# Finer-grained waits before the attention score matmuls, and a different order of two VectorE steps at the end of each strip

A Trainium2 kernel in raw Bass, reviewed for correctness before it was run.

## The reference

~~~python
import numpy as np
import jax
import jax.numpy as jnp
def _softmax(x, axis=-1):
    return jax.nn.softmax(x, axis=axis)
def _gelu(x):
    return jax.nn.gelu(x, approximate=True)
def _silu(x):
    return jax.nn.silu(x)
def _sigmoid(x):
    return jax.nn.sigmoid(x)
def _layernorm(x, axis=-1, eps=1e-5):
    m = jnp.mean(x, axis=axis, keepdims=True)
    v = jnp.var(x, axis=axis, keepdims=True)
    return (x - m) / jnp.sqrt(v + eps)
def _scatter_add(tgt, idx, src, axis=0):
    return tgt.at[idx].add(src)
def _segment_sum(src, seg, n):
    return jax.ops.segment_sum(src, seg, n)
kernel_name = 'mk_conv_preact_d1_conv_nchw256_f5c960'
def setup_inputs(seed: int = 0):
    np.random.seed(seed)
    _w = jnp.asarray
    def _rec_inputs():
        import jax
        import jax.numpy as jnp
        _gk = jax.random.key(seed)
        x = -0.0003482 + 1 * jax.random.normal(jax.random.fold_in(_gk, 1), (8, 256, 96, 96), jnp.float32)
        return x
    x = _rec_inputs()
    def _L0_conv_setup():
        import jax, jax.numpy as jnp
        import numpy as np
        NUM_HEADS = 8
        DIM_HEAD_QK = 32
        DIM_HEAD_V = 32
        BLOCK = 8
        HALO = 3
        WIN = BLOCK + 2 * HALO
        SCALE = DIM_HEAD_QK ** (-0.5)
        def rel_logits_1d(q, rel_k, permute_mask):
            N, H, W, d = q.shape
            rel_size = rel_k.shape[0]
            win = (rel_size + 1) // 2
            x = jnp.einsum('nhwd,rd->nhwr', q, rel_k)
            x = x.reshape(N * H, W, rel_size)
            x = jnp.pad(x, ((0, 0), (0, 0), (0, 1))).reshape(N * H, -1)
            x = jnp.pad(x, ((0, 0), (0, rel_size - W)))
            x = x.reshape(N * H, W + 1, rel_size)[:, :W, win - 1:]
            x = jnp.broadcast_to(x.reshape(N, H, 1, W, win), (N, H, win, W, win))
            return jnp.transpose(x, permute_mask)
        def pos_embed_rel(q, height_rel, width_rel):
            BH, NB, HW, d = q.shape
            qb = q.reshape(-1, BLOCK, BLOCK, d)
            rel_w = rel_logits_1d(qb, width_rel, (0, 1, 3, 2, 4))
            rel_h = rel_logits_1d(jnp.swapaxes(qb, 1, 2), height_rel, (0, 3, 1, 4, 2))
            return (rel_h + rel_w).reshape(BH, NB, HW, WIN * WIN)
        key = jax.random.key(seed)
        k1, k2, k3, k4, k5 = jax.random.split(key, 5)
        dim = 256
        std = dim ** (-0.5)
        x = jax.random.normal(k1, (8, 256, 96, 96), dtype=jnp.float32)
        q_weight = jax.random.normal(k2, (256, 256), dtype=jnp.float32) * std
        kv_weight = jax.random.normal(k3, (512, 256), dtype=jnp.float32) * std
        height_rel = jax.random.normal(k4, (2 * WIN - 1, DIM_HEAD_QK), dtype=jnp.float32) * SCALE
        width_rel = jax.random.normal(k5, (2 * WIN - 1, DIM_HEAD_QK), dtype=jnp.float32) * SCALE
        return {'x': x, 'q_weight': q_weight, 'kv_weight': kv_weight, 'height_rel': height_rel, 'width_rel': width_rel}
    _L0_conv_all = _L0_conv_setup()
    _L0_conv_in = {k: v for k, v in _L0_conv_all.items() if k in ('q_weight', 'kv_weight', 'height_rel', 'width_rel', )}
    del _L0_conv_all
    return {
        "x": x,
        "L0_conv_q_weight": _L0_conv_in["q_weight"],
        "L0_conv_kv_weight": _L0_conv_in["kv_weight"],
        "L0_conv_height_rel": _L0_conv_in["height_rel"],
        "L0_conv_width_rel": _L0_conv_in["width_rel"],
    }
def reference(x, L0_conv_q_weight, L0_conv_kv_weight, L0_conv_height_rel, L0_conv_width_rel):
    import jax
    import jax.numpy as jnp
    def _L0_conv_ref(x, q_weight, kv_weight, height_rel, width_rel):
        import jax, jax.numpy as jnp
        import numpy as np
        NUM_HEADS = 8
        DIM_HEAD_QK = 32
        DIM_HEAD_V = 32
        BLOCK = 8
        HALO = 3
        WIN = BLOCK + 2 * HALO
        SCALE = DIM_HEAD_QK ** (-0.5)
        def rel_logits_1d(q, rel_k, permute_mask):
            N, H, W, d = q.shape
            rel_size = rel_k.shape[0]
            win = (rel_size + 1) // 2
            x = jnp.einsum('nhwd,rd->nhwr', q, rel_k)
            x = x.reshape(N * H, W, rel_size)
            x = jnp.pad(x, ((0, 0), (0, 0), (0, 1))).reshape(N * H, -1)
            x = jnp.pad(x, ((0, 0), (0, rel_size - W)))
            x = x.reshape(N * H, W + 1, rel_size)[:, :W, win - 1:]
            x = jnp.broadcast_to(x.reshape(N, H, 1, W, win), (N, H, win, W, win))
            return jnp.transpose(x, permute_mask)
        def pos_embed_rel(q, height_rel, width_rel):
            BH, NB, HW, d = q.shape
            qb = q.reshape(-1, BLOCK, BLOCK, d)
            rel_w = rel_logits_1d(qb, width_rel, (0, 1, 3, 2, 4))
            rel_h = rel_logits_1d(jnp.swapaxes(qb, 1, 2), height_rel, (0, 3, 1, 4, 2))
            return (rel_h + rel_w).reshape(BH, NB, HW, WIN * WIN)
        B, C, H, W = x.shape
        nhb, nwb = (H // BLOCK, W // BLOCK)
        nb = nhb * nwb
        q = jnp.einsum('bchw,oc->bohw', x, q_weight)
        q = q.reshape(B * NUM_HEADS, DIM_HEAD_QK, nhb, BLOCK, nwb, BLOCK)
        q = jnp.transpose(q, (0, 1, 3, 5, 2, 4)).reshape(B * NUM_HEADS, DIM_HEAD_QK, BLOCK * BLOCK, nb)
        q = jnp.swapaxes(q, 1, 3)
        kv = jnp.einsum('bchw,oc->bohw', x, kv_weight)
        kv = jnp.pad(kv, ((0, 0), (0, 0), (HALO, HALO), (HALO, HALO)))
        h_idx = jnp.arange(nhb)[:, None] * BLOCK + jnp.arange(WIN)[None, :]
        w_idx = jnp.arange(nwb)[:, None] * BLOCK + jnp.arange(WIN)[None, :]
        kv = kv[:, :, h_idx, :][:, :, :, :, w_idx]
        kv = jnp.transpose(kv, (0, 1, 2, 4, 3, 5)).reshape(B * NUM_HEADS, DIM_HEAD_QK + DIM_HEAD_V, nb, WIN * WIN)
        kv = jnp.transpose(kv, (0, 2, 3, 1))
        k, v = (kv[..., :DIM_HEAD_QK], kv[..., DIM_HEAD_QK:])
        attn = jnp.einsum('bnqd,bnkd->bnqk', q, k) * SCALE
        attn = attn + pos_embed_rel(q, height_rel, width_rel)
        attn = jax.nn.softmax(attn, axis=-1)
        out = jnp.einsum('bnqk,bnkd->bnqd', attn, v)
        out = jnp.swapaxes(out, 1, 3)
        out = out.reshape(-1, BLOCK, BLOCK, nhb, nwb)
        out = jnp.transpose(out, (0, 3, 1, 4, 2)).reshape(B, NUM_HEADS * DIM_HEAD_V, H, W)
        return out
    def _gn(v, G=32, eps=1e-5):
        B_, C_, H_, W_ = v.shape
        g = v.reshape(B_, G, C_ // G, H_, W_)
        m = jnp.mean(g, axis=(2, 3, 4), keepdims=True)
        s = jnp.var(g, axis=(2, 3, 4), keepdims=True)
        return ((g - m) / jnp.sqrt(s + eps)).reshape(v.shape)
    def _ln_c(v, eps=1e-6):
        m = jnp.mean(v, axis=1, keepdims=True)
        s = jnp.var(v, axis=1, keepdims=True)
        return (v - m) / jnp.sqrt(s + eps)
    def _ln_t(v, eps=1e-5):
        m = jnp.mean(v, axis=-1, keepdims=True)
        s = jnp.var(v, axis=-1, keepdims=True)
        return (v - m) / jnp.sqrt(s + eps)
    def _to_tokens(v):
        B_, C_, H_, W_ = v.shape
        return v.reshape(B_, C_, H_ * W_).transpose(0, 2, 1)
    def _from_tokens(t, like):
        B_, C_, H_, W_ = like.shape
        return t.transpose(0, 2, 1).reshape(B_, C_, H_, W_)
    x = x + _L0_conv_ref(_gn(x), L0_conv_q_weight, L0_conv_kv_weight, L0_conv_height_rel, L0_conv_width_rel)
    return x
_drawn_inputs = setup_inputs
def setup_inputs(seed=0):
    import zlib
    import numpy as np
    out = dict(_drawn_inputs(seed))
    spreads = {}
    factors = {}
    for name, (base, spread) in spreads.items():
        noise = np.random.default_rng([zlib.crc32(name.encode()), seed]).standard_normal(out[name].shape)
        drawn = base * np.exp(spread * noise) if base else spread * noise
        out[name] = jnp.asarray(drawn.astype(out[name].dtype))
    for name, factor in factors.items():
        out[name] = (out[name] * factor).astype(out[name].dtype)
    return out
~~~

## The kernel before

This version passed the check below.

~~~python
import numpy as np
import concourse.bass as bass
from concourse import mybir
from contextlib import ExitStack
F32 = mybir.dt.float32
F16 = mybir.dt.float16
ACT = mybir.ActivationFunctionType
ALU = mybir.AluOpType
AX = mybir.AxisListType
P = 128
IMGS, CH, SIDE = 8, 256, 96
HEADS, DH = 8, 32
BLOCK, HALO = 8, 3
WIN = BLOCK + 2 * HALO
KEYS = WIN * WIN
NQ = BLOCK * BLOCK
NB = SIDE // BLOCK
STRIPS = IMGS * NB
HALVES = CH // P
GROUPS = 2
PAIRS = 2
STEPS = GROUPS * NB
ROWS = 16
COLS = 104
VTILES = COLS // BLOCK
VITEM = [(0,), (1, 2), (3,), (4,), (5, 6), (7,), (8,), (9,), (10, 11), (12,)]
VITEMS = len(VITEM)
assert sum(VITEM, ()) == tuple(range(VTILES))
CHUNK = 6 * NQ
KCOLS = 32
TASKS = [("q", 0), ("k", 0), ("q", 1), ("k", 1), ("b", 0), ("k", 2), ("b", 1)]
NT = len(TASKS)
NEXT_HALF = NB - 2
PLAN = [[] for _ in range(STEPS)]
for _k in range(NT):
    PLAN[_k].append(("t", _k))
    PLAN[NEXT_HALF + _k].append(("t", _k))
for _v, _step in enumerate((7, 8, 9, 17, 18, 19, 20, 21, 22, 23)):
    PLAN[_step].append(("v", _v))
PROJ = sum(map(len, PLAN))
AHEAD = NT + VITEMS
VX_STEP = NT
assert PROJ == 2 * NT + VITEMS and all(len(step) == 1 for step in PLAN)
BATCH = 4
CLASSES = 2 * BLOCK
SCALE = float(DH) ** -0.5
EPS = 1e-5
NSTAT = 6
TAB = 12
def build(nc, x, wq, wk, wv, relw, relh, onehot_c, ident_c, mean8_c, out):
    ctx = ExitStack()
    with ctx:
        def sb(name, shape, dt):
            return ctx.enter_context(nc.sbuf_tensor(name, shape, dt))
        def pb(name):
            return ctx.enter_context(nc.psum_tensor(name, [P, 512], F32))
        def sem(name):
            return ctx.enter_context(nc.semaphore(name))
        xraw = sb("xraw", [P, 2, HALVES, WIN * SIDE], F32)
        xs = sb("xs", [P, 2, 2, HALVES, COLS, ROWS], F16)
        xn = sb("xn", [P, SIDE, WIN], F32)
        kmix = sb("kmix", [P, GROUPS, PAIRS, COLS, WIN], F16)
        qdiag = sb("qdiag", [P, GROUPS, 2, NB, PAIRS, 2 * NQ], F16)
        bdiag = sb("bdiag", [P, GROUPS, NB, PAIRS, 2 * NQ], F16)
        knat = sb("knat", [P, COLS // KCOLS, 2, KCOLS * WIN], F16)
        vt = sb("vt", [P, 2, 2, VTILES, CH], F16)
        qnat = sb("qnat", [P, 2, 2, CHUNK], F16)
        bnat = sb("bnat", [P, 2, 2, CHUNK], F16)
        prob = sb("prob", [P, 2, PAIRS, ROWS, ROWS], F32)
        pt = sb("pt", [P, 2, 2, 2, PAIRS, P], F16)
        negmax = sb("negmax", [P, 2, PAIRS], F32)
        sums = sb("sums", [P, 2, BATCH, PAIRS], F32)
        rinv = sb("rinv", [P, BATCH, PAIRS], F32)
        osb = sb("osb", [P, NB, GROUPS * PAIRS, DH], F32)
        ostage = sb("ostage", [P, HALVES, BLOCK, SIDE], F32)
        w_hl = sb("w_hl", [P, 3, 2, HALVES, CH], F16)
        r_hl = sb("r_hl", [P, 2, CLASSES, P], F16)
        onehot = sb("onehot", [P, KEYS], F16)
        ident = sb("ident", [P, P], F32)
        mean8 = sb("mean8", [P, P], F32)
        table = sb("table", [P, STRIPS + 2, TAB], F32)
        cur = sb("cur", [P, TAB], F32)
        bst = sb("bst", [P, HALVES, 2 * NB, 6], F32)
        mv = sb("mv", [P, HALVES, 2], F32)
        mvall = sb("mvall", [P, IMGS, HALVES, 2], F32)
        stat = sb("stat", [P, 6, IMGS * HALVES], F32)
        wraw, rraw = (vt[:, k].rearrange("p s m c -> p (s m c)").bitcast(F32)[:, 0:n]
                      for k, n in enumerate((3 * HALVES * CH, CLASSES * P)))
        wraw = wraw.rearrange("p (w c) -> p w c", w=3)
        rraw = rraw.rearrange("p (k c) -> p k c", k=CLASSES)
        scores = [pb("scores0"), pb("scores1")]
        ptps = [pb("ptps0"), pb("ptps1")]
        flat = xs[:].rearrange("p k s h c r -> p (k s h c r)").bitcast(F32)
        ROWS8 = HALVES * BLOCK * SIDE
        chunk = [xraw[:, k, :, 0:BLOCK * SIDE] for k in range(2)]
        chunk += [flat[:, ROWS8 * k:ROWS8 * k + ROWS8].rearrange("p (h c) -> p h c", h=HALVES)
                  for k in range(NSTAT - 2)]
        obank = [pb("obank0"), pb("obank1")]
        proj = [pb("proj0"), pb("proj1")]
        const_in = sem("const_in")
        rel_zero = sem("rel_zero")
        zeros_set = sem("zeros_set")
        stat_in = [sem(f"stat_in{n}") for n in range(NSTAT)]
        stat_used = sem("stat_used")
        w_scaled = sem("w_scaled")
        w_hi = sem("w_hi")
        w_lo = sem("w_lo")
        dve_step = sem("dve_step")
        pool_step = sem("pool_step")
        passed = sem("passed")
        passed_sp = sem("passed_sp")
        moments = sem("moments")
        averaged = sem("averaged")
        rooted = sem("rooted")
        table_set = sem("table_set")
        x_in = [sem("x_in0"), sem("x_in1")]
        xs_ready = sem("xs_ready")
        proj_done = sem("proj_done")
        proj_hi = sem("proj_hi")
        proj_lo = sem("proj_lo")
        moved = [sem(f"moved_{kind}{c}") for kind, c in TASKS]
        diag_done = sem("diag_done")
        s_done = sem("s_done")
        max_done = sem("max_done")
        exp_done = sem("exp_done")
        pt_done = sem("pt_done")
        pt_hi = sem("pt_hi")
        pt_lo = sem("pt_lo")
        pv_done = sem("pv_done")
        o_out = sem("o_out")
        fin_done = sem("fin_done")
        res_done = sem("res_done")
        out_sem = sem("out_sem")
        stage_in = sem("stage_in")
        MOVE = 16 * 2 * PAIRS
        N_CONST = 16 * (6 + 8)
        ZEROS = 7
        HEAD = 2
        STAT_HEAD = NSTAT
        block = ctx.enter_context(nc.Block())
        @block.sync
        def _(sp):
            for i, w in enumerate((wq, wk, wv)):
                sp.dma_start(wraw[:, i, :], w.rearrange("p h c -> p (h c)")).then_inc(const_in, 16)
            sp.dma_start(onehot[:], onehot_c).then_inc(const_in, 16)
            sp.dma_start(ident[:], ident_c).then_inc(const_in, 16)
            sp.dma_start(mean8[:], mean8_c).then_inc(const_in, 16)
            sp.wait_ge(rel_zero, 1)
            for h in range(4):
                dst = rraw[DH * h:DH * h + DH]
                sp.dma_start(dst[:, 0:BLOCK, DH * h + WIN:DH * h + 2 * WIN], relw).then_inc(const_in, 16)
                sp.dma_start(dst[:, BLOCK:CLASSES, DH * h:DH * h + WIN], relh).then_inc(const_in, 16)
            def load_rows(dst, b, n, row0, rows, done):
                sp.dma_start(dst, x[b, :, :, bass.ds(n * BLOCK + row0, rows), :]
                             .rearrange("p h r w -> p h (r w)")).then_inc(done, 16)
            with sp.Fori(0, IMGS) as b:
                for n in range(NB):
                    sp.wait_ge(stat_used, b * NB + (n + 1 - NSTAT + STAT_HEAD))
                    load_rows(chunk[n % NSTAT], b, n, HALO, BLOCK, stat_in[n % NSTAT])
            sp.wait_ge(stat_used, STRIPS + STAT_HEAD)
            def pieces(g, kind, c):
                for r in range(PAIRS):
                    own, other = slice(64 * r, 64 * r + 64), slice(64 - 64 * r, 128 - 64 * r)
                    if kind == "k":
                        c0 = HALO + KCOLS * c
                        for hl, rows in enumerate((own, other)):
                            yield (kmix[rows, g, r, c0:c0 + KCOLS, :].rearrange("p c r -> p (c r)"),
                                   knat[own, c, hl, :])
                    else:
                        diag, nat = (qdiag[:, g, 0], qnat[:, c, 0]) if kind == "q" else (bdiag[:, g], bnat[:, c, 1])
                        for i in range(2):
                            to, at = other.start + DH * i, own.start + DH * i
                            yield (diag[to:to + DH, 6 * c:6 * c + 6, r, NQ * i:NQ * i + NQ],
                                   nat[at:at + DH].rearrange("p (m q) -> p m q", q=NQ))
            def half_strip(g, numbers):
                for k, number in enumerate(numbers):
                    kind, c = TASKS[k]
                    sp.wait_ge(proj_lo, number + 1)
                    sp.sem_inc(passed_sp, 1)
                    for dst, src in pieces(g, kind, c):
                        sp.dma_start(dst, src).then_inc(moved[k], 16)
            half_strip(0, range(NT))
            order = [(s, item) for s in range(STEPS) for item in PLAN[s]]
            numbers = [n for n, (s, item) in enumerate(order) if item[0] == "t"]
            with sp.Fori(0, STRIPS // 2) as t2:
                p0 = sp.snap(t2 * (2 * PROJ) + AHEAD)
                for k in range(2):
                    half_strip(1, [p0 + (PROJ * k + n) for n in numbers[:NT]])
                    half_strip(0, [p0 + (PROJ * k + n) for n in numbers[NT:]])
        @block.gpsimd
        def _(pool):
            nc.gpsimd.memset(qdiag[:].rearrange("p g s m r q -> p (g s m r q)"), 0.0).then_inc(zeros_set, 1)
            nc.gpsimd.memset(bdiag[:].rearrange("p g m r q -> p (g m r q)"), 0.0).then_inc(zeros_set, 1)
            nc.gpsimd.memset(kmix[:].rearrange("p g s c r -> p (g s c r)"), 0.0).then_inc(zeros_set, 1)
            nc.gpsimd.memset(prob[:].rearrange("p a b c r -> p (a b c r)"), 0.0).then_inc(zeros_set, 1)
            pool.wait_ge(stat_used, STRIPS + STAT_HEAD)
            strips = xs[:].rearrange("p k s h c r -> p (k s h) c r")
            nc.gpsimd.memset(strips[:, :, 0:HALO, :], 0.0).then_inc(zeros_set, 1)
            nc.gpsimd.memset(strips[:, :, HALO + SIDE:COLS, :], 0.0).then_inc(zeros_set, 1)
            nc.gpsimd.memset(strips[:, :, HALO:HALO + SIDE, WIN:ROWS], 0.0).then_inc(zeros_set, 1)
            pool.wait_ge(zeros_set, ZEROS)
            pool.wait_ge(table_set, 1)
            def normalise(par, t, loads):
                pool.wait_ge(x_in[par], loads)
                pool.sem_inc(passed, 1)
                pool.sem_clear(pool_step)
                nc.gpsimd.tensor_copy(cur[:].unsqueeze(1), table[:, t:t + 1, :] if isinstance(t, int) else table[:, bass.ds(t, 1), :]).then_inc(pool_step, 1)
                pool.wait_ge(pool_step, 1)
                done = 1
                for h in range(HALVES):
                    raw = xraw[:, par, h, :].rearrange("p (r c) -> p c r", c=SIDE)
                    for kind, (r0, r1) in enumerate(((0, HALO), (HALO, HALO + BLOCK), (HALO + BLOCK, WIN))):
                        e = 4 * kind + 2 * h
                        nc.gpsimd.tensor_scalar(xn[:, :, r0:r1], raw[:, :, r0:r1],
                                                cur[:, e:e + 1], cur[:, e + 1:e + 2], ALU.mult, ALU.add)\
                            .then_inc(pool_step, 1)
                        done += 1
                    pool.wait_ge(pool_step, done)
                    hi = xs[:, par, 0, h, HALO:HALO + SIDE, 0:WIN]
                    lo = xs[:, par, 1, h, HALO:HALO + SIDE, 0:WIN]
                    nc.gpsimd.tensor_scalar(hi, xn[:], 1.0, None, ALU.mult).then_inc(pool_step, 1)
                    done += 1
                    pool.wait_ge(pool_step, done)
                    nc.gpsimd.tensor_tensor(lo, xn[:], hi, ALU.subtract).then_inc(pool_step, 1)
                    done += 1
                    pool.wait_ge(pool_step, done)
                pool.sem_inc(xs_ready, 1)
            def load_rows(dst, b, n, done):
                pool.dma_start(dst, x[b, :, :, bass.ds(n * BLOCK, WIN), :]
                               .rearrange("p h r w -> p h (r w)")).then_inc(done, 16)
            for k in range(2):
                load_rows(xraw[:, k], 0, k, x_in[k])
            for k in range(2):
                normalise(k, k, 16)
            def strip(k, t, b, n, next_b, next_n):
                centre = xraw[:, k, :, :].rearrange("p h (r c) -> p h r c", c=SIDE)[:, :, HALO:HALO + BLOCK, :]
                pool.dma_start(ostage[:].rearrange("p h r c -> p h (r c)"),
                               centre.rearrange("p h r c -> p h (r c)")).then_inc(stage_in, 16)
                pool.wait_ge(stage_in, t * 16 + 16)
                pool.sem_inc(passed, 1)
                pool.wait_ge(moved[NT - 1], t * (2 * MOVE) + 2 * MOVE)
                pool.sem_inc(passed, 1)
                load_rows(xraw[:, k], next_b, next_n, x_in[k])
                normalise(k, t + 2, (t - k) * 8 + 32)
                pool.wait_ge(res_done, t * 3 + (3 + HEAD))
                pool.sem_inc(passed, 1)
                pool.dma_start(out[b, :, :, bass.ds(n * BLOCK, BLOCK), :], ostage[:]).then_inc(out_sem, 16)
                pool.wait_ge(out_sem, t * 16 + 16)
                pool.sem_inc(passed, 1)
            def image(b, next_b):
                with pool.Fori(0, NB // 2 - 1) as n2:
                    for k in range(2):
                        strip(k, pool.snap(n2 * 2 + b * NB + k), b, n2 * 2 + k, b, n2 * 2 + (k + 2))
                for k in range(2):
                    t = b * NB + (NB - 2 + k)
                    strip(k, t if isinstance(t, int) else pool.snap(t), b, NB - 2 + k, next_b, k)
            with pool.Fori(0, IMGS - 1) as b:
                image(b, b + 1)
            image(IMGS - 1, 0)
        def qview(par, hl, h, c):
            c0 = HALO + 48 * c
            return xs[:, par, hl, h, c0:c0 + 48, HALO:HALO + BLOCK]
        def kview(par, hl, h, c):
            c0 = HALO + KCOLS * c
            return xs[:, par, hl, h, c0:c0 + KCOLS, 0:WIN]
        PASSES = ((0, 0), (0, 1), (1, 0))
        @block.tensor
        def _(pe):
            pe.sem_inc(pv_done, HEAD)
            pe.wait_ge(const_in, N_CONST)
            pe.wait_ge(moments, 1)
            nc.tensor.matmul(obank[0][:, 0:16], mean8[:], stat[:, 0, :], start=True, stop=True).then_inc(averaged, 1)
            pe.wait_ge(moments, 2)
            nc.tensor.matmul(obank[0][:, 16:32], mean8[:], stat[:, 1, :], start=True, stop=True).then_inc(averaged, 1)
            def bank_of(p):
                number, bank = p
                if not isinstance(number, int) or number >= 2:
                    pe.wait_ge(proj_lo, number - 1)
                return proj[bank]
            def task(k, g, par, idx):
                kind, c = TASKS[k]
                tps = bank_of(idx)
                if kind == "b":
                    first = True
                    for cls in range(CLASSES):
                        for ws, ms in PASSES:
                            src = qnat[:, c, ms, :]
                            dst = tps[:, 0:CHUNK]
                            if cls < BLOCK:
                                v, o = (a.rearrange("p (m j i) -> p m j i", i=BLOCK, j=BLOCK)[:, :, cls, :]
                                        for a in (src, dst))
                            else:
                                v, o = (a.rearrange("p (a i) -> p a i", i=BLOCK)[:, :, cls - BLOCK]
                                        for a in (src, dst))
                            mm = nc.tensor.matmul(o, r_hl[:, ws, cls, :], v, start=first,
                                                  stop=(cls == CLASSES - 1 and ws == 1), skip_group_check=True)
                            first = False
                else:
                    w = 0 if kind == "q" else 1
                    n = 0
                    for h in range(HALVES):
                        for ws, ms in PASSES:
                            if kind == "q":
                                v, cols = qview(par, ms, h, c), CHUNK
                            else:
                                v, cols = kview(par, ms, h, c), KCOLS * WIN
                            mm = nc.tensor.matmul(tps[:, 0:cols], w_hl[:, w, ws, h, P * g:P * g + P], v,
                                                  start=(n == 0), stop=(n == 5))
                            n += 1
                mm.then_inc(proj_done, 1)
            def values(item, par, idx):
                vps = bank_of(idx)
                for i, m in enumerate(VITEM[item]):
                    n = 0
                    for h in range(HALVES):
                        for ws, ms in PASSES:
                            tile = xs[:, par, ws, h, BLOCK * m:BLOCK * m + BLOCK, :].rearrange("p c r -> p (c r)")
                            mm = nc.tensor.matmul(vps[:, CH * i:CH * i + CH], tile, w_hl[:, 2, ms, h, :],
                                                  start=(n == 0), stop=(n == 5))
                            n += 1
                mm.then_inc(proj_done, 1)
            def score(s, q, half):
                g, m, buf = s // NB, s % NB, s % 2
                if q is not None:
                    pe.wait_ge(exp_done, q - 1)
                if m == 0:
                    pe.wait_ge(diag_done, half * 4)
                    for k in range(NT):
                        pe.wait_ge(moved[k], half * MOVE)
                for r in range(PAIRS):
                    o = scores[buf][:, KEYS * r:KEYS * r + KEYS]
                    keys = kmix[:, g, r, BLOCK * m:BLOCK * m + WIN, :]
                    nc.tensor.matmul(o, qdiag[:, g, 0, m, r, :], keys, start=True, stop=False)
                    nc.tensor.matmul(o, qdiag[:, g, 1, m, r, :], keys, start=False, stop=False)
                    mm = nc.tensor.matmul(o, bdiag[:, g, m, r, :], onehot[:], start=False, stop=True)
                mm.then_inc(s_done, 1)
            def turn(s, q):
                buf = s % 2
                pe.wait_ge(exp_done, q + 1)
                if not isinstance(q, int) or q >= 2:
                    pe.wait_ge(pt_lo, q - 1 + HEAD)
                for tile in range(2):
                    for r in range(PAIRS):
                        c = (tile * PAIRS + r) * P
                        keys = prob[:, buf, r, BLOCK * tile:BLOCK * tile + BLOCK, :].rearrange("p c r -> p (c r)")
                        mm = nc.tensor.transpose(ptps[buf][:, c:c + P], keys, ident[:])
                mm.then_inc(pt_done, 1)
            def weigh(s, q, par, batches, fins):
                g, m, buf = s // NB, s % NB, s % 2
                pe.wait_ge(pt_lo, q + (1 + HEAD))
                ops = obank[(s // BATCH) % 2]
                if m % BATCH == 0:
                    pe.wait_ge(o_out, batches)
                    if fins is not None:
                        pe.wait_ge(res_done, fins)
                for r in range(PAIRS):
                    o = ops[:, (m % BATCH * PAIRS + r) * 64:(m % BATCH * PAIRS + r) * 64 + 64]
                    c = 64 * (PAIRS * g + r)
                    n = 0
                    for tile in range(2):
                        for ws, ms in PASSES:
                            mm = nc.tensor.matmul(o, pt[:, buf, ws, tile, r, :],
                                                  vt[:, par, ms, m + tile, c:c + 64],
                                                  start=(n == 0), stop=(n == 5))
                            n += 1
                mm.then_inc(pv_done, 1)
            def finish(bt, batches):
                fps = obank[(bt + 3) % 2]
                pe.wait_ge(o_out, batches)
                for j in range(BATCH):
                    m = BATCH * bt + j
                    mm = nc.tensor.transpose(fps[:, P * j:P * j + P],
                                             osb[:, m, :, :].rearrange("p r d -> p (r d)"), ident[:])
                mm.then_inc(fin_done, 1)
            pe.wait_ge(zeros_set, ZEROS)
            pe.wait_ge(w_lo, 2)
            pe.wait_ge(xs_ready, 1)
            for k in range(NT):
                task(k, 0, 0, (k, k % 2))
            for m in range(VITEMS):
                values(m, 0, (NT + m, (NT + m) % 2))
            score(0, None, 1)
            score(1, None, 1)
            turn(0, 0)
            with pe.Fori(0, STRIPS // 2) as t2:
                q0 = pe.snap(t2 * (2 * STEPS))
                p0 = pe.snap(t2 * (2 * PROJ) + AHEAD)
                b0 = pe.snap(t2 * 12)
                f0 = pe.snap(t2 * 6)
                x0 = pe.snap(t2 * 2)
                g0 = pe.snap(t2 * 4)
                n = 0
                for k in range(2):
                    for s in range(STEPS):
                        q = q0 + (STEPS * k + s)
                        score((s + 2) % STEPS, q + 2, g0 + (2 * k + (2 if s + 2 == NB else 3)))
                        turn((s + 1) % STEPS, q + 1)
                        if s == 0:
                            pe.wait_ge(proj_lo, p0 + (n - 1))
                            values_ready = p0 + n
                        if s == BATCH:
                            pe.wait_ge(proj_lo, values_ready)
                        turned = {5: 1, 0: -1, 1: 0}.get(s // BATCH)
                        weigh(s, q, k, b0 + (6 * k + s // BATCH - 1 + HEAD),
                              None if turned is None else f0 + (3 * k + turned + HEAD))
                        if s == VX_STEP:
                            pe.wait_ge(xs_ready, x0 + (k + 2))
                        for what, j in PLAN[s]:
                            p = (p0 + n, (AHEAD + n) % 2)
                            if what == "v":
                                values(j, 1 - k, p)
                            elif s < NEXT_HALF:
                                task(j, 1, k, p)
                            else:
                                task(j, 0, 1 - k, p)
                            n += 1
                        if s in (16, 20):
                            bt = (s - 16) // 4
                            finish(bt, b0 + (6 * k + 4 + bt + HEAD))
                    finish(2, b0 + (6 * k + 6 + HEAD))
        @block.scalar
        def _(act):
            act.wait_ge(w_scaled, 1)
            nc.scalar.activation(w_hl[:, :, 0, :, :].rearrange("p w h c -> p w (h c)"), wraw, ACT.Copy)\
                .then_inc(w_hi, 1)
            nc.scalar.activation(r_hl[:, 0, :, :], rraw, ACT.Copy).then_inc(w_hi, 1)
            act.wait_ge(moments, 3)
            nc.scalar.activation(stat[:, 5, :], stat[:, 4, :], ACT.Sqrt).then_inc(rooted, 1)
            def task(k, p, halves):
                kind, c = TASKS[k]
                tps = proj[p[1]]
                act.wait_ge(proj_done, p[0] + 1)
                if not isinstance(halves, int):
                    act.wait_ge(moved[k], halves * MOVE)
                if kind == "k":
                    nc.scalar.activation(knat[:, c, 0, :], tps[:, 0:KCOLS * WIN], ACT.Copy).then_inc(proj_hi, 1)
                else:
                    dst = qnat if kind == "q" else bnat
                    nc.scalar.activation(dst[:, c, 0, :], tps[:, 0:CHUNK], ACT.Copy).then_inc(proj_hi, 1)
            def values(item, par, p):
                m, n = VITEM[item][0], len(VITEM[item])
                act.wait_ge(proj_done, p[0] + 1)
                nc.scalar.activation(vt[:, par, 0, m:m + n, :].rearrange("p m c -> p (m c)"),
                                     proj[p[1]][:, 0:n * CH], ACT.Copy).then_inc(proj_hi, 1)
            def expo(s, q, batches):
                buf, m = s % 2, s % NB
                act.wait_ge(max_done, q + 1)
                if not isinstance(q, int):
                    act.wait_ge(pt_done, q - 1)
                if batches is not None:
                    act.wait_ge(o_out, batches)
                for r in range(PAIRS):
                    e = nc.scalar.activation(prob[:, buf, r, 0:WIN, 0:WIN],
                                             scores[buf][:, KEYS * r:KEYS * r + KEYS]
                                             .rearrange("p (c r) -> p c r", r=WIN), ACT.Exp, bias=negmax[:, buf, r:r + 1],
                                             accum_out=sums[:, (s // BATCH) % 2, m % BATCH, r:r + 1])
                e.then_inc(exp_done, 1)
            def high(s, q):
                buf = s % 2
                act.wait_ge(pt_done, q + 1)
                if not isinstance(q, int):
                    act.wait_ge(pv_done, q - 1 + HEAD)
                nc.scalar.activation(pt[:, buf, 0, :, :, :].rearrange("p t r c -> p (t r c)"),
                                     ptps[buf][:, :], ACT.Copy).then_inc(pt_hi, 1)
            act.wait_ge(zeros_set, ZEROS)
            act.wait_ge(w_lo, 2)
            for k in range(NT):
                task(k, (k, k % 2), 0)
            for m in range(VITEMS):
                values(m, 0, (NT + m, (NT + m) % 2))
            expo(0, 0, None)
            expo(1, 1, None)
            high(0, 0)
            with act.Fori(0, STRIPS // 2) as t2:
                q0 = act.snap(t2 * (2 * STEPS))
                p0 = act.snap(t2 * (2 * PROJ) + AHEAD)
                h0 = act.snap(t2 * 4 + 1)
                b0 = act.snap(t2 * 12)
                n = 0
                for k in range(2):
                    for s in range(STEPS):
                        q = q0 + (STEPS * k + s)
                        for what, j in PLAN[s - 1] if s else ():
                            p = (p0 + n, (AHEAD + n) % 2)
                            if what == "v":
                                values(j, 1 - k, p)
                            else:
                                task(j, p, h0 + (2 * k + (s - 1 >= NEXT_HALF)))
                            n += 1
                        high((s + 1) % STEPS, q + 1)
                        new = (s + 2) % BATCH == 0
                        expo((s + 2) % STEPS, q + 2,
                             b0 + (6 * k + (s + 2) // BATCH - 1 + HEAD) if new else None)
                    for what, j in PLAN[STEPS - 1]:
                        values(j, 1 - k, (p0 + n, (AHEAD + n) % 2))
                        n += 1
        @block.vector
        def _(dve):
            own = [0]
            def settle(ins):
                own[0] += 1
                ins.then_inc(dve_step, 1)
                dve.wait_ge(dve_step, own[0])
            dve.sem_inc(stat_used, STAT_HEAD)
            for done in (pt_lo, o_out, res_done):
                dve.sem_inc(done, HEAD)
            nc.vector.memset(rraw, 0.0).then_inc(rel_zero, 1)
            dve.wait_ge(const_in, N_CONST)
            dve.wait_ge(rel_zero, 1)
            nc.vector.tensor_scalar(wraw[:, 1, :], wraw[:, 1, :], SCALE, None, ALU.mult).then_inc(w_scaled, 1)
            dve.wait_ge(w_scaled, 1)
            dve.wait_ge(w_hi, 1)
            nc.vector.tensor_tensor(w_hl[:, :, 1, :, :].rearrange("p w h c -> p w (h c)"), wraw,
                                    w_hl[:, :, 0, :, :].rearrange("p w h c -> p w (h c)"), ALU.subtract)\
                .then_inc(w_lo, 1)
            dve.wait_ge(w_hi, 2)
            nc.vector.tensor_tensor(r_hl[:, 1, :, :], rraw, r_hl[:, 0, :, :], ALU.subtract).then_inc(w_lo, 1)
            half = BLOCK * SIDE // 2
            with dve.Fori(0, IMGS) as b:
                for n in range(NB):
                    dve.wait_ge(stat_in[n % NSTAT], b * (16 * NB // NSTAT) + 16 * (n // NSTAT + 1))
                    for h in range(HALVES):
                        for c in range(2):
                            st = nc.vector.bn_stats(bst[:, h, 2 * n + c, :],
                                                    chunk[n % NSTAT][:, h, half * c:half * c + half])
                    st.then_inc(stat_used, 1)
                dve.wait_ge(stat_used, b * NB + (NB + STAT_HEAD))
                dve.sem_inc(passed, 1)
                for h in range(HALVES):
                    st = nc.vector.bn_aggr(mv[:, h, :], bst[:, h, :, :])
                st.then_inc(dve_step, 1)
                dve.wait_ge(dve_step, b * 2 + 1)
                nc.vector.tensor_copy(mvall[:, bass.ds(b, 1), :, :], mv[:].unsqueeze(1)).then_inc(dve_step, 1)
                dve.wait_ge(dve_step, b * 2 + 2)
            own[0] = 2 * IMGS
            means = mvall[:].rearrange("p b h s -> p (b h) s")[:, :, 0]
            varis = mvall[:].rearrange("p b h s -> p (b h) s")[:, :, 1]
            nc.vector.tensor_copy(stat[:, 0, :], means).then_inc(moments, 1)
            dve.wait_ge(averaged, 1)
            settle(nc.vector.tensor_copy(stat[:, 2, :], obank[0][:, 0:16]))
            settle(nc.vector.tensor_tensor(stat[:, 3, :], means, stat[:, 2, :], ALU.subtract))
            settle(nc.vector.tensor_tensor(stat[:, 3, :], stat[:, 3, :], stat[:, 3, :], ALU.mult))
            nc.vector.tensor_tensor(stat[:, 1, :], varis, stat[:, 3, :], ALU.add).then_inc(moments, 1)
            dve.wait_ge(averaged, 2)
            nc.vector.tensor_scalar(stat[:, 4, :], obank[0][:, 16:32], EPS, None, ALU.add).then_inc(moments, 1)
            dve.wait_ge(rooted, 1)
            settle(nc.vector.reciprocal(stat[:, 3, :], stat[:, 5, :]))
            settle(nc.vector.tensor_tensor(stat[:, 5, :], stat[:, 3, :], stat[:, 3, :], ALU.mult))
            settle(nc.vector.tensor_tensor(stat[:, 5, :], stat[:, 5, :], stat[:, 4, :], ALU.mult))
            settle(nc.vector.tensor_scalar(stat[:, 5, :], stat[:, 5, :], -0.5, 1.5, ALU.mult, ALU.add))
            settle(nc.vector.tensor_tensor(stat[:, 3, :], stat[:, 3, :], stat[:, 5, :], ALU.mult))
            settle(nc.vector.scalar_tensor_tensor(out=stat[:, 1, :], in0=stat[:, 2, :], scalar=-1.0,
                                                  in1=stat[:, 3, :], op0=ALU.mult, op1=ALU.mult))
            settle(nc.vector.memset(table[:].rearrange("p t e -> p (t e)"), 0.0))
            for b in range(IMGS):
                for e in range(2):
                    src = stat[:, 3 if e == 0 else 1, 2 * b:2 * b + 2]
                    for kind in range(3):
                        dst = table[:, NB * b:NB * b + NB, 4 * kind + e:4 * kind + e + 3:2]
                        first, last = (1 if kind == 0 else 0), (NB - 1 if kind == 2 else NB)
                        settle(nc.vector.tensor_copy(dst[:, first:last, :],
                                                     src.unsqueeze(1).to_broadcast([P, last - first, 2])))
            nc.vector.memset(negmax[:].rearrange("p a b -> p (a b)"), 0.0).then_inc(table_set, 1)
            dve.wait_ge(zeros_set, ZEROS)
            step0 = own[0]
            def lo_of(dst, src, hi):
                return nc.vector.tensor_tensor(dst, src, hi, ALU.subtract)
            def task(k, p):
                kind, c = TASKS[k]
                dve.wait_ge(proj_hi, p[0] + 1)
                if kind == "k":
                    lo_of(knat[:, c, 1, :], proj[p[1]][:, 0:KCOLS * WIN], knat[:, c, 0, :]).then_inc(proj_lo, 1)
                else:
                    nat = qnat if kind == "q" else bnat
                    lo_of(nat[:, c, 1, :], proj[p[1]][:, 0:CHUNK], nat[:, c, 0, :]).then_inc(proj_lo, 1)
            def diagonal(k, g, p):
                kind, c = TASKS[k]
                if kind == "q":
                    dve.wait_ge(proj_lo, p[0] + 1)
                for h in range(4):
                    d0 = DH * h
                    place = (slice(6 * c, 6 * c + 6), h // 2, slice(NQ * (h % 2), NQ * (h % 2) + NQ))
                    if kind == "q":
                        ins = nc.vector.tensor_copy(
                            qdiag[d0:d0 + DH, g, :, place[0], place[1], place[2]],
                            qnat[d0:d0 + DH, c].rearrange("p s (m q) -> p s m q", q=NQ))
                    elif kind == "b":
                        ins = nc.vector.tensor_copy(
                            bdiag[d0:d0 + DH, g, place[0], place[1], place[2]],
                            bnat[d0:d0 + DH, c, 0].rearrange("p (m q) -> p m q", q=NQ))
                if kind != "k":
                    ins.then_inc(diag_done, 1)
            def values(item, par, p):
                m, n = VITEM[item][0], len(VITEM[item])
                hi, lo = (vt[:, par, hl, m:m + n, :].rearrange("p m c -> p (m c)") for hl in range(2))
                dve.wait_ge(proj_hi, p[0] + 1)
                lo_of(lo, proj[p[1]][:, 0:n * CH], hi).then_inc(proj_lo, 1)
            def maxima(s, q):
                buf = s % 2
                dve.wait_ge(s_done, q + 1)
                nc.vector.tensor_reduce(negmax[:, buf, :],
                                        scores[buf][:, 0:PAIRS * KEYS].rearrange("p (r k) -> p r k", r=PAIRS),
                                        axis=AX.X, op=ALU.max, negate=True).then_inc(max_done, 1)
            def low(s, q):
                buf = s % 2
                dve.wait_ge(pt_hi, q + 1)
                lo_of(pt[:, buf, 1, :, :, :].rearrange("p t r c -> p (t r c)"), ptps[buf][:, :],
                      pt[:, buf, 0, :, :, :].rearrange("p t r c -> p (t r c)")).then_inc(pt_lo, 1)
            def outputs(s, q, steps):
                g, bt = s // NB, (s % NB) // BATCH
                dve.wait_ge(pv_done, q + (1 + HEAD))
                nc.vector.reciprocal(rinv[:], sums[:, (s // BATCH) % 2, :, :]).then_inc(dve_step, 1)
                dve.wait_ge(dve_step, steps + 1)
                for half_ in range(2):
                    p0 = NQ * half_
                    src = obank[(s // BATCH) % 2][p0:p0 + NQ, :].rearrange("p (m r c) -> p m r c", m=BATCH, r=PAIRS)[
                        :, :, :, DH * half_:DH * half_ + DH]
                    ins = nc.vector.tensor_tensor(
                        osb[p0:p0 + NQ, BATCH * bt:BATCH * bt + BATCH, PAIRS * g:PAIRS * g + PAIRS, :], src,
                        rinv[p0:p0 + NQ, :, :].unsqueeze(3).to_broadcast([NQ, BATCH, PAIRS, DH]), ALU.mult)
                ins.then_inc(o_out, 1)
                return steps + 1
            def residual(bt, idx, staged):
                dve.wait_ge(fin_done, idx + 1)
                if staged is not None:
                    dve.wait_ge(stage_in, staged)
                c0 = BATCH * bt * BLOCK
                for h in range(HALVES):
                    src = obank[(bt + 3) % 2][:].rearrange("p (m h j i) -> p h i m j", m=BATCH, h=HALVES, j=BLOCK)[:, h]
                    dst = ostage[:, h, :, c0:c0 + BATCH * BLOCK].rearrange("p i (m j) -> p i m j", j=BLOCK)
                    ins = nc.vector.tensor_tensor(dst, src, dst, ALU.add)
                ins.then_inc(res_done, 1)
            for k in range(NT):
                task(k, (k, k % 2))
                diagonal(k, 0, (k, k % 2))
            for m in range(VITEMS):
                values(m, 0, (NT + m, (NT + m) % 2))
            maxima(0, 0)
            maxima(1, 1)
            low(0, 0)
            per = 6
            with dve.Fori(0, STRIPS // 2) as t2:
                q0 = dve.snap(t2 * (2 * STEPS))
                p0 = dve.snap(t2 * (2 * PROJ) + AHEAD)
                d0 = dve.snap(t2 * (2 * per) + step0)
                f0 = dve.snap(t2 * 6)
                o0 = dve.snap(t2 * 32)
                n, d = 0, 0
                for k in range(2):
                    for s in range(STEPS):
                        q = q0 + (STEPS * k + s)
                        maxima((s + 2) % STEPS, q + 2)
                        for what, j in PLAN[s - 1] if s else ():
                            p = (p0 + n, (AHEAD + n) % 2)
                            if what == "v":
                                values(j, 1 - k, p)
                            else:
                                task(j, p)
                            n += 1
                        low((s + 1) % STEPS, q + 1)
                        for what, j in PLAN[s - 1] if s else ():
                            if what == "t":
                                diagonal(j, 1 if s - 1 < NEXT_HALF else 0, p)
                        if s % BATCH == BATCH - 1:
                            outputs(s, q, d0 + d)
                            d += 1
                        if s in (17, 21):
                            bt = (s - 17) // 4
                            residual(bt, f0 + (3 * k + bt), o0 + (16 * k + 16) if bt == 0 else None)
                    for what, j in PLAN[STEPS - 1]:
                        values(j, 1 - k, (p0 + n, (AHEAD + n) % 2))
                        n += 1
                    residual(2, f0 + (3 * k + 2), None)
                    assert n == PROJ * (k + 1) and d == per * (k + 1)
def kernel(x, L0_conv_q_weight, L0_conv_kv_weight, L0_conv_height_rel, L0_conv_width_rel):
    import concourse.bacc as bacc
    from concourse.bass_utils import run_bass_kernel_spmd as run
    x = np.asarray(x)
    q_w, kv_w = np.asarray(L0_conv_q_weight), np.asarray(L0_conv_kv_weight)
    h_rel, w_rel = np.asarray(L0_conv_height_rel), np.asarray(L0_conv_width_rel)
    xp = np.zeros((IMGS, P, HALVES, SIDE + 2 * HALO, SIDE), np.float32)
    xp[:, :, :, HALO:HALO + SIDE] = x.reshape(IMGS, 4, 2, DH, SIDE, SIDE).transpose(0, 1, 3, 2, 4, 5)\
        .reshape(IMGS, P, HALVES, SIDE, SIDE)
    def lay(w):
        return np.ascontiguousarray(w.reshape(CH, 4, 2, DH).transpose(1, 3, 2, 0).reshape(P, HALVES, CH))
    kv = kv_w.reshape(HEADS, 2, DH, CH)
    windows = np.arange(WIN)[None, :] + (WIN - 1) - np.arange(BLOCK)[:, None]
    arrays = {
        "x": xp,
        "wq": lay(q_w),
        "wk": lay(kv[:, 0].reshape(CH, CH)),
        "wv": lay(kv[:, 1].reshape(CH, CH)),
        "relw": np.ascontiguousarray(w_rel[windows].transpose(2, 0, 1)),
        "relh": np.ascontiguousarray(h_rel[windows].transpose(2, 0, 1)),
    }
    oh = np.zeros((4, DH, WIN, WIN), np.float16)
    for a in range(WIN):
        oh[:, a, :, a] = 1
        oh[:, WIN + a, a, :] = 1
    arrays["onehot"] = oh.reshape(P, KEYS)
    arrays["ident"] = np.eye(P, dtype=np.float32)
    arrays["mean8"] = np.kron(np.eye(P // 8), np.full((8, 8), 1 / 8)).astype(np.float32)
    nc = bacc.Bacc("TRN2", target_bir_lowering=False, num_devices=1)
    args = [nc.dram_tensor("in_" + n, a.shape, mybir.dt.from_np(a.dtype), kind="ExternalInput").ap()
            for n, a in arrays.items()]
    out = nc.dram_tensor("out_x", (IMGS, P, HALVES, SIDE, SIDE), F32, kind="ExternalOutput").ap()
    build(nc, *args, out)
    r = run(nc, [{"in_" + n: a for n, a in arrays.items()}], core_ids=[0])
    got = r.results[0]["out_x"]
    return np.ascontiguousarray(got.reshape(IMGS, 4, DH, 2, SIDE, SIDE).transpose(0, 1, 3, 2, 4, 5)
                                .reshape(IMGS, CH, SIDE, SIDE))
~~~

## The change

The score matmuls used to wait at the first block of each half strip for every projection copy of that half. The new code waits for each chunk of q, k and bias only at the first block that reads it, using a `FIRST_BLOCK` table derived from the chunk and window geometry. At the last step of a strip, VectorE now divides out the finished batch before it splits the next transposed probabilities, so that TensorE's final transposes can start earlier. The arithmetic is unchanged.

~~~diff
--- before.py
+++ after.py
@@ -132,8 +132,10 @@
         res_done = sem("res_done")
         out_sem = sem("out_sem")
         stage_in = sem("stage_in")
         MOVE = 16 * 2 * PAIRS
+        FIRST_BLOCK = {"q": (0, NB // 2), "b": (0, NB // 2),
+                       "k": [max(0, (HALO + KCOLS * c - WIN) // BLOCK + 1) if c else 0 for c in range(3)]}
         N_CONST = 16 * (6 + 8)
         ZEROS = 7
         HEAD = 2
         STAT_HEAD = NSTAT
@@ -322,12 +324,13 @@
             def score(s, q, half):
                 g, m, buf = s // NB, s % NB, s % 2
                 if q is not None:
                     pe.wait_ge(exp_done, q - 1)
-                if m == 0:
-                    pe.wait_ge(diag_done, half * 4)
-                    for k in range(NT):
+                for k, (kind, c) in enumerate(TASKS):
+                    if m == FIRST_BLOCK[kind][c]:
                         pe.wait_ge(moved[k], half * MOVE)
+                if m in FIRST_BLOCK["b"]:
+                    pe.wait_ge(diag_done, half * 4 - (1 if m == 0 else 0))
                 for r in range(PAIRS):
                     o = scores[buf][:, KEYS * r:KEYS * r + KEYS]
                     keys = kmix[:, g, r, BLOCK * m:BLOCK * m + WIN, :]
                     nc.tensor.matmul(o, qdiag[:, g, 0, m, r, :], keys, start=True, stop=False)
@@ -392,9 +395,9 @@
                 n = 0
                 for k in range(2):
                     for s in range(STEPS):
                         q = q0 + (STEPS * k + s)
-                        score((s + 2) % STEPS, q + 2, g0 + (2 * k + (2 if s + 2 == NB else 3)))
+                        score((s + 2) % STEPS, q + 2, g0 + (2 * k + (2 if NB <= s + 2 < STEPS else 3 if s + 2 >= STEPS else 1)))
                         turn((s + 1) % STEPS, q + 1)
                         if s == 0:
                             pe.wait_ge(proj_lo, p0 + (n - 1))
                             values_ready = p0 + n
@@ -656,15 +659,18 @@
                                 values(j, 1 - k, p)
                             else:
                                 task(j, p)
                             n += 1
-                        low((s + 1) % STEPS, q + 1)
+                        if s != STEPS - 1:
+                            low((s + 1) % STEPS, q + 1)
                         for what, j in PLAN[s - 1] if s else ():
                             if what == "t":
                                 diagonal(j, 1 if s - 1 < NEXT_HALF else 0, p)
                         if s % BATCH == BATCH - 1:
                             outputs(s, q, d0 + d)
                             d += 1
+                        if s == STEPS - 1:
+                            low((s + 1) % STEPS, q + 1)
                         if s in (17, 21):
                             bt = (s - 17) // 4
                             residual(bt, f0 + (3 * k + bt), o0 + (16 * k + 16) if bt == 0 else None)
                     for what, j in PLAN[STEPS - 1]:
~~~

## The check

The check is the build for the chip, then a run in the instruction-level simulator with its race detector on. The run must end, and the outputs must be finite and agree with the reference within bounds. The ways it can end:

A. it passes
B. a data race: two accesses to the same memory (SBUF, PSUM or DRAM) that nothing orders, a PSUM bank conflict among them
C. a semaphore race: a wait that different increments can meet, or an increment or clear that is not ordered with a wait and can change what the wait sees
D. deadlock or hang: instructions wait on each other for ever, whether the build finds the cycle, the simulator stops, or the run times out
E. NaN or inf turns up in an output or on the way
F. wrong values: finite, but they differ from the reference by more than the check allows
G. a read of memory that was never written or still holds another tile's data, or an access out of bounds
H. the build refuses the kernel: no space, an operand or instruction that the hardware rules do not allow, or a check of the builder such as low-precision accumulation
I. the chip stops the program with an error

## The review, before the run

**The table.** Block `m` reads `kmix` columns 8m to 8m+13. Chunk `c` of k fills columns 3+32c to 34+32c.
- Chunk 1 starts at column 35. Block 2 ends at 29 and block 3 at 37, and the formula gives 21//8+1 = 3.
- Chunk 2 starts at column 67. Block 6 ends at 61 and block 7 at 69, and the formula gives 53//8+1 = 7.
- The q and b chunks hold six blocks each, so 0 and 6 are right.

Columns outside the chunks are the zeroed halo.

**Half numbers.** Waits now also fall in the middle of a half, so `half` must be right at every step. Strip T = 2·t2+k has halves 2T+1 and 2T+2, and the next strip begins with 2T+3. With `g0` = 4·t2, the new expression gives 2k+1 for s+2 < 12, 2k+2 for 12 to 23, and 2k+3 above. The old expression gave 3 for s+2 < 12, which would have hung at block 3; the change corrects that. The prelude passes 1.

**`diag_done`.** VectorE increments it in task order q0, q1, b0, b1. The wait for `half * 4 - 1` at block 0 covers q0, q1 and b0. Block 6 waits for the fourth. Both q diagonals are therefore complete before any score of the half.

**`moved[k]`, the place that deserves the least trust.** Some PE waits now follow PE's issue of the same task for the next half.
- In group 1, q1 is awaited at s=16 and the next q1 task is issued at s=12.
- In group 1, k2 is awaited at s=17 and the next k2 task is issued at s=15.
- In group 0, q1 is awaited at s=4 and the next is issued at s=2.

So four later DMAs may be incrementing the semaphore around the wait. The Trainium skill ("DMA: Bandwidth & Descriptors") warns that partial completions of a later DMA can fill an earlier count.

That cannot happen here. ScalarE runs `act.wait_ge(moved[k], halves * MOVE)` before it overwrites the staging tile. The later DMAs follow through `proj_hi`, `proj_lo` and SP's `sp.wait_ge(proj_lo, number + 1)`. All 64 increments of half h therefore precede every increment of half h+1.

The passing version already had this shape. Pool's `pool.wait_ge(moved[NT - 1], ...)` is not ordered against the b1 copies of the next half either.

**Reads beside writes still in flight.** With later chunks possibly landing, blocks 0 to 5 touch only `qdiag` and `bdiag` entries m ≤ 5, and the copies of chunk 1 touch m ≥ 6. The column ranges of `kmix` are disjoint for the same reason. Copies for the next half go to the other `g`.

**Overwriting group g.** Group 0's last score is issued at s=9 and its new tasks begin at s=10. Group 1's last score is at s=21 and its new tasks begin at s=0. PE order plus the `proj_done` chain orders the writes after the reads, and neither depended on the removed waits.

**VectorE reorder at s=23.** `outputs(23)` waits for `weigh(23, q)`. That needs `pt_lo` ≥ q+1+HEAD, which the `low` at s=22 supplied. Before it, PE runs `score(1, q+2)` and `turn(0, q+1)`, which need `exp_done` and at most `pt_lo` ≥ q+HEAD. Nothing on that path needs the delayed `low(0, q+1)`, so there is no cycle. `weigh(0)` of the next strip waits for that `low` explicitly, and VectorE reaches it without PE passing that point. Each step still runs `low` once.

**Buffers around the reorder.**
- `pt`: `high` waits on `pv_done`, and `low` waits on `pt_hi`.
- `ptps`: `turn` waits on `pt_lo`.
- `sums`: `expo` waits on `o_out` at each new batch.
- `obank[1]`: `finish(2)` waits for the sixth `o_out`, after `outputs(23)` has read the bank.
- `dve_step`: the order of `outputs` calls and the count `d` are unchanged.

**Last trip.** Score steps 22 and 23 of the last strip wait for half 193. PE and SP still produce it from the wrapped reload.

**Build and numerics.** Shapes, operands and accumulation flags are untouched. The new wait values use the same register arithmetic as before, with a few more expressions on PE. No tile is read earlier than its first write.

Chances: A 88%, B 3%, C 4%, D 2%, E 0.5%, F 1%, G 0.5%, H 1%, I 0%.
Forecast: A

## The result

The version failed with a semaphore race.

~~~text
SemaphoreRace: The program ends on core 0 but no engine of the core is ordered after these semaphore increments. Wait for each on core 0 before the program ends (a plain Pool drain also waits for Pool's own DMAs):
  semaphore $132 moved_k2: SP (I-436) (incremented it to 12304), SP (I-437) (incremented it to 12320), SP (I-438) (incremented it to 12336), SP (I-439) (incremented it to 12352)
  semaphore $133 moved_b1: SP (I-444) (incremented it to 12304), SP (I-445) (incremented it to 12320), SP (I-446) (incremented it to 12336), SP (I-447) (incremented it to 12352)
~~~

## The repair

A later version passed the same check. Against the failing version:

~~~diff
--- before.py
+++ after.py
@@ -189,6 +189,8 @@
                 for k in range(2):
                     half_strip(1, [p0 + (PROJ * k + n) for n in numbers[:NT]])
                     half_strip(0, [p0 + (PROJ * k + n) for n in numbers[NT:]])
+            for k in range(NT):
+                sp.wait_ge(moved[k], (2 * STRIPS + 1) * MOVE)
         @block.gpsimd
         def _(pool):
             nc.gpsimd.memset(qdiag[:].rearrange("p g s m r q -> p (g s m r q)"), 0.0).then_inc(zeros_set, 1)
@@ -396,7 +398,7 @@
                 for k in range(2):
                     for s in range(STEPS):
                         q = q0 + (STEPS * k + s)
-                        score((s + 2) % STEPS, q + 2, g0 + (2 * k + (2 if NB <= s + 2 < STEPS else 3 if s + 2 >= STEPS else 1)))
+                        score((s + 2) % STEPS, q + 2, g0 + (2 * k + 1 + (s + 2) // NB))
                         turn((s + 1) % STEPS, q + 1)
                         if s == 0:
                             pe.wait_ge(proj_lo, p0 + (n - 1))
~~~

## Which parts matter

Each of these was run through the same check:

- only the part of the repair at lines 192 to 192 (from `@block.gpsimd`) of the failing version: passed the check
- only the part of the repair at lines 399 to 399 (from `score((s + 2) % STEPS, q + 2, g0 + (2 * k + (2 if NB <= s + 2 < STEPS `) of the failing version: failed with a semaphore race, as before

## Why

**The fault.** The change moved each `moved[k]` wait to the first block that reads that chunk:

`if m == FIRST_BLOCK[kind][c]:`

The old code waited for all seven under `if m == 0:`. For every half that is fully scored, the sum of the waits is the same. The last half is different, because it is only partly scored.

**Counting halves.** `MOVE` is 16·2·2 = 64: four copies of 16 per task and half. SP runs one `half_strip` before its loop and two for each of the 96 strips, which makes 193 halves. Each `moved` semaphore therefore ends at 193·64 = 12352. Half 192 ends at 12288, so the last four copies raise it to 12304, 12320, 12336 and 12352. These are the four values in the message, for `moved_k2` and `moved_b1`.

**Who waits for half 193.** Scores run two steps ahead. In the last strip (`t2` = 47, `k` = 1), s=22 and s=23 call `score` for steps 0 and 1, which are blocks 0 and 1 of half 193. No further block of that half is ever scored.
- Block 0 matches q0, k0 and b0. Block 1 matches nothing.
- k1 is awaited at block 3, q1 and b1 at block 6, and k2 at block 7. None of these blocks is reached.
- ScalarE's `act.wait_ge(moved[k], halves * MOVE)` reaches at most half 192 (188+1+2+1).
- Pool's `pool.wait_ge(moved[NT - 1], t * (2 * MOVE) + 2 * MOVE)` also stops at 192 for t = 95.

In the version before, `for k in range(NT):` under `m == 0` waited for all seven tasks of half 193 at s=22. That look-ahead score was the only thing that closed the final copies.

**Why only two semaphores are named.** q1 and k1 have no wait of their own for half 193 either. In `TASKS` order both come before b0, which PE does await, while k2 and b1 come after it. The message fits a checker that takes a later completion on SP's queue to cover earlier copies. That is an inference; no run tests it.

**The repair.** After its loop SP now waits, for every task:

`sp.wait_ge(moved[k], (2 * STRIPS + 1) * MOVE)`

The target is 12352, the exact final count, so an engine is ordered after the last increment before the program ends. This part alone passed. It is a real cure: the copies are awaited, not hidden. It waits for all seven semaphores. Waiting only for `moved[5]` and `moved[6]` would answer the two names in the message, but that was not run.

The other part rewrites the half number as `g0 + (2 * k + 1 + (s + 2) // NB)`. For s+2 from 2 to 25 it gives 2k+1, 2k+2 and 2k+3 in the same ranges as the nested conditional. Alone it failed as before, so it has nothing to do with the fault.

The VectorE reordering and the block table stay in the passing version, so neither needed undoing.

**Not settled.** `diag_done` also ends one above the last count PE asks for (772 against 771), yet the message does not name it and the run with only the SP waits passed. The evidence does not show which rule spares it.

## On a chip

The output values should not suffer, because by the code nothing reads chunks k2 and b1 of half 193, and several steps and the last output copy still follow the `proj_lo` counts that let SP issue them. Without the wait no engine waits for these copies to land before the end, so a late one could still write SBUF or its semaphore after the program is over; the skill page on DMA says a semaphore must be 0 at its first DMA use, but nothing shown says what a late increment does there.

## The review in hindsight

The step that went wrong is "Score steps 22 and 23 of the last strip wait for half 193. PE and SP still produce it from the wrapped reload." It asked whether the waits could be met, not whether every increment had a wait. It also treated half 193 as awaited as a whole.

The review's own table held the answer. Steps 22 and 23 score only blocks 0 and 1, while it had confirmed blocks 3, 6 and 7 as the places where k1, q1/b1 and k2 are awaited. Setting the two side by side leaves the last copies of k2 and b1 without a waiter.

The argument "All 64 increments of half h therefore precede every increment of half h+1" is sound for halves that have a successor. Half 193 has none, so ScalarE's wait never covers it. Letter C was weighed only as increments of two halves mixing, and got 4%.

The half numbers, the table, the reuse of the groups and the VectorE reorder were rightly cleared, and the passing version keeps them all.

## What to carry to other kernels

When a wait for a whole set is split into waits at each first use, check the last trip: a look-ahead that runs only part of a round will skip the later waits. For every semaphore that a DMA raises, compute its final count and find the line on some engine that waits for exactly that count before the program ends (a plain Pool drain also waits for Pool's own DMAs). A copy whose data is never read still has to be covered by a wait or, for Pool's own DMAs, by a plain Pool drain; one wait for each semaphore at the tail of the issuing engine passed this check.
